# A change to a kernel

A Trainium2 kernel in raw Bass. Each change is traced through the code before it is run; then its result is given, and at the end why.

## The inputs

From the reference program:

~~~python
kernel_name = 'mk_seq_postln_d1_jaxref_r4_1d5d1b'
~~~

The reference program's inputs, by name, type and shape:

~~~text
L0_attn_hidden_states: float32 [4, 512, 512]
L0_attn_Wq: float32 [512, 1024]
L0_attn_Wk: float32 [512, 1024]
L0_attn_Wv: float32 [512, 2048]
L0_attn_Wg: float32 [512, 2048]
L0_attn_Ws: float32 [512, 1024]
L0_attn_Wo: float32 [2048, 512]
L0_attn_g_norm_weight: float32 [128]
L0_ffn_U: float32 [8, 512, 64]
L0_ffn_V: float32 [8, 64, 512]
L0_ffn_W1: float32 [512, 512]
L0_ffn_b1: float32 [512]
L0_ffn_W2: float32 [512, 8]
L0_ffn_b2: float32 [8]
~~~

## The kernel

This version passes the check below. Parts that the changes do not touch are left out, as marked.

~~~python
from contextlib import ExitStack
import concourse.bass as bass
from concourse import mybir
from concourse.alu_op_type import AluOpType as ALU
ACT = mybir.ActivationFunctionType
F32 = mybir.dt.float32
F32R = mybir.dt.float32r
AX_X = mybir.AxisListType.X
P = 128
BANK = 512
B, T, D = 4, 512, 512
H, DK, DV, M = 16, 64, 128, 64
# ... lines 13 to 17 left out
CH = T // P
CELLS = PAIRS * B
VW = 2 * DV
NT = B * CH
KR = K_EXP * R_EXP
class Cell:
    def __init__(self, j, b):
        self.j, self.b = j, b
    def shifted(self, by):
        return Cell(self.j, self.b + by)
# ... lines 28 to 30 left out
    def count(self, per_cell, k=0):
        fixed = per_cell * self.b + k
        return fixed if self.j is None else self.j * (per_cell * B) + fixed
P_USES = ["vg0", "vg1", "wo0", "wo1", "vg2", "vg3", "s", "q", "k", "a0", "a1"]
AHEAD = ("s", "q", "k", "a0", "a1")
def p_turn(cell, use):
# ... lines 37 to 47 left out
    n, before = line[at - 2] if at >= 2 else (None, None)
    return at % 2, None if n is None else (cell.shifted(n - cell.b), before)
class Carried:
    def __init__(self, nc, ctx):
        self.nc = nc
        def sb(name, shape, dt=F32):
            return ctx.enter_context(nc.sbuf_tensor(name, shape, dt))
        def sem(name):
            return ctx.enter_context(nc.semaphore(name))
# ... lines 57 to 73 left out
        with ExitStack() as early:
            def later(name, shape, dt=F32):
                return early.enter_context(nc.sbuf_tensor(name, shape, dt))
            with ExitStack() as turned:
                self.v_raw = turned.enter_context(nc.sbuf_tensor("v_raw", [P, KT, KR], F32))
            ut_lo = later("ut_lo", [P, KT, D], F32R)
            self.u_raw = later("u_raw", [P, KT, D])
            with ExitStack() as split:
                self.w1_raw = split.enter_context(nc.sbuf_tensor("w1_raw", [P, KT, D], F32))
# ... lines 83 to 96 left out
    def prep_high(self, act, n):
        if n % KT == 0:
            act.wait_ge((self.v_in, self.u_in)[n // KT], 16)
        self.nc.scalar.activation(self.prep_part(n, 0), self.prep_raw(n), ACT.Copy).then_inc(self.prep_hi, 1)
    def prep_low(self, pool, n):
# ... lines 102 to 104 left out
        self.nc.gpsimd.tensor_tensor(self.prep_part(n, 1), self.prep_raw(n), self.prep_part(n, 0).bitcast(F32),
                                     ALU.subtract).then_inc(self.prep_lo, 1)
    def w1_high(self, act, kt):
        if kt == 0:
            act.wait_ge(self.w1_in, 16)
        self.nc.scalar.activation(self.w1[0][:, kt, :], self.w1_raw[:, kt, :], ACT.Copy).then_inc(self.w1_hi_done, 1)
    def w1_low(self, pool, kt):
        pool.wait_ge(self.w1_hi_done, kt + 1)
        self.nc.gpsimd.tensor_tensor(self.w1[1][:, kt, :], self.w1_raw[:, kt, :],
                                     self.w1[0][:, kt, :].bitcast(F32), ALU.subtract).then_inc(self.w1_lo_done, 1)
    def w2_high(self, act):
        act.wait_ge(self.w2_in, 16)
        act.wait_ge(self.w2_zeroed, 1)
        self.nc.scalar.activation(self.w2_pad[:, :, 0:K_EXP], self.w2_raw[:], ACT.Copy).then_inc(self.w2_hi_done, 1)
    def w2_low(self, dve):
        dve.wait_ge(self.w2_hi_done, 1)
        self.nc.vector.tensor_tensor(self.w2_pad[:, :, K_EXP:2 * K_EXP], self.w2_raw[:],
                                     self.w2_pad[:, :, 0:K_EXP].bitcast(F32), ALU.subtract).then_inc(self.w2_lo_done, 1)
# ... lines 123 to 137 left out
    def norm1_apply(self, dve, g):
        dve.wait_ge(self.rstd1, g + 1)
        for t in range(CH):
            self.nc.vector.tensor_scalar(self.tile(g, t), self.tile(g, t), self.mv1[:, t, 0:1], self.rs1[:, t:t + 1],
                                         ALU.subtract, ALU.mult).then_inc(self.x1_done, 1)
# ... lines 143 to 148 left out
    def x_high(self, act, g, kt, bank_):
        act.wait_ge(self.x_turned, g * KT + kt + 1)
        self.nc.scalar.activation(self.x1t[0][:, kt, :], bank_[:], ACT.Copy).then_inc(self.x_hi, 1)
    def x_low(self, dve, g, kt, bank_):
        dve.wait_ge(self.x_hi, g * KT + kt + 1)
        self.nc.vector.tensor_tensor(self.x1t[1][:, kt, :], bank_[:], self.x1t[0][:, kt, :].bitcast(F32),
                                     ALU.subtract).then_inc(self.x_lo, 1)
def build(nc, x, XT, Wq, Wk, Wv, Wg, Ws, Wo, g_norm, UT, VT, W1, b1, W2, b2, out):
    with ExitStack() as whole:
# ... lines 158 to 160 left out
        block = whole.enter_context(nc.Block())
# ... lines 162 to 183 left out
def attention(nc, whole, car, x, XT, Wq, Wk, Wv, Wg, Ws, Wo, g_norm, UT, VT, W1, b1, W2, b2):
    acc, ident, minus_half = car.acc, car.ident, car.minus_half
    ctx = ExitStack()
    with ctx:
        def sb(name, shape, dt=F32):
            return ctx.enter_context(nc.sbuf_tensor(name, shape, dt))
        def bank(name):
            return whole.enter_context(nc.psum_tensor(name, [P, BANK], F32))
        def sem(name):
            return whole.enter_context(nc.semaphore(name))
# ... lines 194 to 203 left out
        wvg_hi = sb("wvg_hi", [P, KT, 2 * VW], F32R)
        wvg_lo = sb("wvg_lo", [P, KT, 2 * VW], F32R)
        wo_hi = sb("wo_hi", [P, 7, HALF], F32R)
        wo_lo = sb("wo_lo", [P, 7, HALF], F32R)
        sums = sb("sums", [P, 2, CH, P])
        a21 = sb("a21", [P, 2, P])
        raw = sb("raw", [P, 3, BANK])
        e_t = sb("e_t", [P, 2, T])
        e_tok = sb("e_tok", [P, CH, 4, M])
        k_tok = sb("k_tok", [P, CH - 1, P])
        rz_tok = sb("rz_tok", [P, CH, P])
        hk = sb("hk", [P, CH - 1, P])
        ok = sb("ok", [P, CH, 2, M])
        pz = sb("pz", [P, CH, 2, M])
# ... lines 218 to 228 stand in the diff
        with ExitStack() as product:
            yt_hi = product.enter_context(nc.sbuf_tensor("yt_hi", [P, 2, 3, P], F32R))
            yt_lo = product.enter_context(nc.sbuf_tensor("yt_lo", [P, 2, 3, P], F32R))
            s_hi, s_lo = [None, None], [None, None]
            for half in range(2):
                s_hi[half] = product.enter_context(nc.sbuf_tensor(f"s_hi{half}", [P, CH, P], F32R))
                s_lo[half] = product.enter_context(nc.sbuf_tensor(f"s_lo{half}", [P, CH, P], F32R))
        ww_t = sb("ww_t", [P, CH, 2, P])
        pz_t = sb("pz_t", [P, T])
        rz_t = sb("rz_t", [P, T])
        sb("rest", [P, CH * DV])
        ws_t = sb("ws_t", [P, CH, 2, P])
        causal = sb("causal", [P, P])
        own = sb("own", [P, 2, M])
        gn = sb("gn", [P, 2])
        top = sb("top", [P, 2 * CH])
        esum = sb("esum", [P, 2 * CH])
        esq = sb("esq", [P, 2 * CH])
# ... lines 247 to 253 stand in the diff
        OB = bank("o")
        XB = bank("xb")
        E_BANK, K_BANK, RZ_BANK, Y_BANK, PZ_BANK = TB[0], SB[1], TB[0], (TB[1], TB[0]), TB[1]
        O_BANK = (OB, TB[1])
        C_BANK = TB[0]
        def u_bank(cell):
            return OB if cell.b == CELLS else SB[0]
        x_in = [None] + [sem(f"x_in{b}") for b in range(1, B)]
        x0_in = [sem(f"x0_in{kt}") for kt in range(KT)]
        acc_in = [sem(f"acc_in{b}") for b in range(B)]
        raw_in = [sem(f"raw_in{i}") for i in range(3)]
        gn_in = sem("gn_in")
        w_hi_done = sem("w_hi_done")
        w_lo_done = sem("w_lo_done")
        wo_scaled, wo_summed, wo_hi_done = sem("wo_scaled"), sem("wo_summed"), sem("wo_hi_done")
        a21_done, s_summed, s_hi_done, s_lo_done = sem("a21_done"), sem("s_summed"), sem("s_hi_done"), sem("s_lo_done")
        m1_done, m24_done, m5_done, u2_done, c_done, a_done = (
            sem("m1_done"), sem("m24_done"), sem("m5_done"), sem("u2_done"), sem("c_done"), sem("a_done"))
        m1_read, m24_read, m5_read, u2_read, c_read = (
            sem("m1_read"), sem("m24_read"), sem("m5_read"), sem("u2_read"), sem("c_read"))
# ... lines 274 to 279 stand in the diff
        s_proj, q_proj, k_proj, vg_proj = sem("s_proj"), sem("q_proj"), sem("k_proj"), sem("vg_proj")
        e_turned, k_turned, rz_turned = sem("e_turned"), sem("k_turned"), sem("rz_turned")
        y_turned, pz_turned = sem("y_turned"), sem("pz_turned")
        scores = sem("scores")
        hk_summed, ok_summed, hv_summed = sem("hk_summed"), sem("ok_summed"), sem("hv_summed")
        weights, values = sem("weights"), sem("values")
        s_clipped, e_done, z_done, rz_done = sem("s_clipped"), sem("e_done"), sem("z_done"), sem("rz_done")
        q_done, k_done, v_done, th_done, gate_done = (
            sem("q_done"), sem("k_done"), sem("v_done"), sem("th_done"), sem("gate_done"))
        e_tok_done, k_tok_done, rz_tok_done = sem("e_tok_done"), sem("k_tok_done"), sem("rz_tok_done")
        scores_masked, weights_masked = sem("scores_masked"), sem("weights_masked")
        hk_kept, hv_kept = sem("hk_kept"), sem("hv_kept")
        ok_scaled, top_done, ok_less_top, exp_done = (
# ... lines 293 to 300 stand in the diff
        def tokens(c):
            return slice(c * P, (c + 1) * P)
        def load_piece(sp, J, name, i):
            slot = raw[:, i % 3, :]
            if name == "sqk":
                w = (Ws, Wq, Wk)[i]
                src = w.rearrange("(k p) n -> p k n", p=P)[:, :, bass.ds(J * P, P)]
                sp.dma_start(slot.rearrange("p (k n) -> p k n", k=KT), src).then_inc(raw_in[i % 3], 16)
            elif name == "vg":
                kt = i - 3
                for half, w in ((0, Wv), (1, Wg)):
                    src = w[kt * P:(kt + 1) * P, bass.ds(J * VW, VW)]
                    sp.dma_start(slot[:, half * VW:(half + 1) * VW], src).then_inc(raw_in[i % 3], 16)
            else:
                h = i - 7
                src = Wo[bass.ds(J * VW + h * DV, DV), :]
# ... lines 317 to 329 left out
        X1 = [bank_v0, bank_v1, TB[0], XB]
        def first(cell):
            return cell.j is None and cell.b == 0
        def sync_part(sp):
# ... lines 334 to 351 left out
            for J in range(1, PAIRS):
                for i in range(9):
                    if i == 0:
                        sp.wait_ge(w_lo_done, J * 7)
                    elif i < 3:
# ... lines 357 to 370 left out
        def split_low(pool, J, i):
            pool.wait_ge(w_hi_done, J * 7 + (i + 1))
            nc.gpsimd.tensor_tensor(part(i, 1), raw[:, i % 3, :], part(i, 0).bitcast(F32),
                                    ALU.subtract).then_inc(w_lo_done, 1)
        row_pieces = raw[:, 1, :], raw[:, 2, :]
        row_groups = ((slice(B11, B11 + 1), row_pieces[0][:, 0:HALF]), (slice(B21, B22 + 1), row_pieces[1]),
                      (slice(T1, T2 + 1), sums[:, 0, :, :].rearrange("p a t -> p (a t)")),
                      (slice(T3, T4 + 1), sums[:, 1, :, :].rearrange("p a t -> p (a t)")))
        def row_sums(pool, J):
# ... lines 380 to 384 left out
            nc.gpsimd.tensor_tensor(t[:, 0, :], w1[:, HALF:D], w1[:, 0:HALF], ALU.subtract).then_inc(wo_summed, 1)
            nc.gpsimd.tensor_tensor(t[:, 2, :], w2[:, HALF:D], w1[:, HALF:D], ALU.subtract).then_inc(wo_summed, 1)
            pool.wait_ge(wo_summed, 4 * J + 1)
            nc.gpsimd.tensor_tensor(t[:, 1, :], w2[:, HALF:D], t[:, 0, :], ALU.subtract).then_inc(wo_summed, 1)
            pool.wait_ge(wo_summed, 4 * J + 3)
            nc.gpsimd.tensor_tensor(t[:, 3, :], w2[:, 0:HALF], t[:, 1, :], ALU.subtract).then_inc(wo_summed, 1)
        def row_lows(pool, J):
            for k, (where, src) in enumerate(row_groups):
                pool.wait_ge(wo_hi_done, 4 * J + k + 1)
                nc.gpsimd.tensor_tensor(wo_lo[:, where, :].rearrange("p k n -> p (k n)"), src,
                                        wo_hi[:, where, :].rearrange("p k n -> p (k n)").bitcast(F32),
                                        ALU.subtract).then_inc(wo_lo_done, 1)
        def sums_low(pool, prev, i):
            pool.wait_ge(s_hi_done, prev.count(2, i + 1))
            nc.gpsimd.tensor_tensor(s_lo[i][:], sums[:, i, :, :], s_hi[i][:].bitcast(F32),
                                    ALU.subtract).then_inc(s_lo_done, 1)
        def cell_gpsimd(pool, cell, J=None, wo_J=None, last=False):
            if J is not None:
                for i in range(3):
                    split_low(pool, J, i)
            if last:
# ... lines 406 to 421 stand in the diff
                    car.prep_low(pool, n)
            if wo_J is not None:
                row_sums(pool, wo_J)
            if J is not None:
                for i in range(3, 7):
                    split_low(pool, J, i)
            if wo_J is not None:
                row_lows(pool, wo_J)
            if cell.b == CELLS - 2:
                for kt in range(KT):
                    car.w1_low(pool, kt)
            pool.wait_ge(ovar_done, cell.count(1, 1))
# ... lines 434 to 449 left out
        def split_high(act, J, i, release):
# ... lines 451 to 453 left out
            nc.scalar.activation(part(i, 0), raw[:, i % 3, :], ACT.Copy).then_inc(w_hi_done, 1)
        def rows_scaled(act, J):
            for i in (7, 8):
                wait_landed(act, J, i)
            for piece in row_pieces:
                nc.scalar.activation(piece, piece, ACT.Copy, scale=gn[:, 1:2]).then_inc(wo_scaled, 1)
        def rows_high(act, J, parts=range(4)):
            if 0 in parts:
                act.wait_ge(wo_scaled, 2 * (J + 1))
            if 0 in parts and J > 0:
                act.wait_ge(a_done, B * J)
            for k in parts:
# ... lines 466 to 468 left out
                nc.scalar.activation(wo_hi[:, where, :].rearrange("p k n -> p (k n)"), src,
                                     ACT.Copy).then_inc(wo_hi_done, 1)
# ... lines 471 to 474 left out
        def queries_scalar(act, m):
            bk, _ = p_turn(m.shifted(-1), "q")
            ps = PB[bk]
            act.wait_ge(q_proj, m.count(1, 1))
            scale = float(DK) ** -0.5
            nc.scalar.activation(q_t[:], ps[:], ACT.Copy, scale=scale).then_inc(q_done, 1)
        def keys_scalar(act, m):
            bk, _ = p_turn(m.shifted(-1), "k")
            act.wait_ge(k_proj, m.count(1, 1))
            nc.scalar.activation(k_t[:], PB[bk][:], ACT.Copy).then_inc(k_done, 1)
        def values_scalar(act, cell, c):
            bk, _ = p_turn(cell, f"vg{c}")
            act.wait_ge(vg_proj, cell.count(CH, c + 1))
            nc.scalar.activation(v_tok[:, c, :], PB[bk][:, 0:VW], ACT.Copy).then_inc(v_done, 1)
            if c >= 2 or not first(cell):
# ... lines 490 to 501 stand in the diff
            nc.scalar.activation(a21[:, half, :], Y_BANK[half][:, 3 * P:], ACT.Copy).then_inc(a21_done, 1)
            nc.scalar.activation(yt_hi[:, half, :, :].rearrange("p a t -> p (a t)"), Y_BANK[half][:, 0:3 * P],
                                 ACT.Copy).then_inc(yt_hi_done, 1)
        def sums_high(act, cell, half):
            act.wait_ge(s_summed, cell.shifted(-1).count(8, 4 * half + 4))
            nc.scalar.activation(s_hi[half][:], sums[:, half, :, :], ACT.Copy).then_inc(s_hi_done, 1)
        def x_high(act, b):
            for kt in range(KT):
                act.wait_ge(*((x0_in[kt], 16) if b == 0 else (x_in[b], 16)))
                nc.scalar.activation(xt_hi[b][:, kt, :], acc[:, b * CH + kt, :], ACT.Copy).then_inc(xt_hi_done, 1)
        def cell_scalar(act, cell, J=None, wo_J=None, last=False):
            nxt = cell.shifted(1)
            act.wait_ge(e_turned, cell.count(1, 1))
            nc.scalar.activation(e_tok[:, :, 1:3, :], E_BANK[:].rearrange("p (c h m) -> p c h m", c=CH, h=2),
                                 ACT.Copy).then_inc(e_tok_done, 1)
            act.wait_ge(k_turned, cell.count(1, 1))
            nc.scalar.activation(k_tok[:].rearrange("p c n -> p (c n)"), K_BANK[:, 0:(CH - 1) * P],
                                 ACT.Copy).then_inc(k_tok_done, 1)
            if J is not None:
                for i, used in ((0, s_proj), (1, q_proj), (2, k_proj)):
                    split_high(act, J, i, (used, J * B))
            if wo_J is not None and wo_J > 0:
                rows_scaled(act, wo_J)
            if last:
                for n in (0, 1):
                    car.prep_high(act, n)
            values_scalar(act, cell, 0)
# ... lines 529 to 549 stand in the diff
                x_high(act, 1)
            act.wait_ge(ok_less_top, cell.count(1, 1))
            flat = ok[:].rearrange("p c h m -> p (c h m)")
            nc.scalar.activation(flat, flat, ACT.Exp).then_inc(exp_done, 1)
            if cell.b == 1:
                x_high(act, 3)
            if last:
                for n in range(KT, 2 * KT):
                    car.prep_high(act, n)
            if cell.b == CELLS - 2:
                for kt in range(KT):
# ... lines 561 to 570 stand in the diff
                rows_high(act, 0, (0, 1))
            elif wo_J is not None:
                rows_high(act, wo_J)
            if J is not None:
                for i in range(3, 6):
                    split_high(act, J, i, (vg_proj, J * (B * CH)))
            if not last:
                slots_scalar(act, nxt)
                queries_scalar(act, nxt)
            if J is not None:
                split_high(act, J, 6, (vg_proj, J * (B * CH)))
            if not last:
                keys_scalar(act, nxt)
            if first(cell):
# ... lines 585 to 589 left out
            for h in range(2):
                act.wait_ge(values, cell.count(2, h + 1))
                for c in range(CH):
                    g = c * 2 + h
                    nc.scalar.activation(y[:, c, h, :], O_BANK[h][:, c * DV:(c + 1) * DV],
                                         ACT.Square, accum_out=osq[:, g:g + 1]).then_inc(osq_done, 1)
        def scalar_part(act):
# ... lines 597 to 608 left out
            nc.scalar.activation(gn[:, 1:2], gn[:, 0:1], ACT.Copy, scale=0.5).then_inc(gn_half, 1)
# ... lines 610 to 615 left out
        def slots_vector(dve, m):
            bk, _ = p_turn(m.shifted(-1), "s")
            dve.wait_ge(s_proj, m.count(1, 1))
            nc.vector.tensor_scalar(e_t[:, m.b % 2, :], PB[bk][:], -CLAMP, CLAMP, ALU.max,
                                    ALU.min).then_inc(s_clipped, 1)
        def sums_vector(dve, m):
            dve.wait_ge(e_done, m.count(1, 1))
            e = e_t[:, m.b % 2, :]
            nc.vector.tensor_tensor_scan(rz_t[:], e, e, 0.0, ALU.add, ALU.bypass).then_inc(z_done, 1)
        def inverse_vector(dve, m):
            dve.wait_ge(z_done, m.count(1, 1))
            nc.vector.reciprocal(rz_t[:], rz_t[:]).then_inc(rz_done, 1)
        def scores_kept(dve, m, h):
            bk, _ = p_turn(m.shifted(-1), f"a{h}")
# ... lines 630 to 640 left out
        def gate_vector(dve, cell, c):
            bk, _ = p_turn(cell, f"vg{c}")
            dve.wait_ge(th_done, cell.count(CH, c + 1))
            if c == 0 and not first(cell):
                dve.wait_ge(y_done, cell.count(2 * CH, 0))
            nc.vector.scalar_tensor_tensor(out=gate[:, c, :], in0=th[:, c % 2, :], scalar=1.0,
                                           in1=PB[bk][:, VW:2 * VW], op0=ALU.add,
                                           op1=ALU.mult).then_inc(gate_done, 1)
        def y_vector(dve, prev):
            dve.wait_ge(orstd_done, prev.count(1, 1))
            dve.wait_ge(gate_done, prev.count(CH, CH))
            for c in range(CH):
                for h in range(2):
                    g = c * 2 + h
                    nc.vector.scalar_tensor_tensor(
                        out=y[:, c, h, :], in0=O_BANK[h][:, c * DV:(c + 1) * DV],
                        scalar=orstd[:, g:g + 1], in1=gate[:, c, h * DV:(h + 1) * DV],
                        op0=ALU.mult, op1=ALU.mult).then_inc(y_done, 1)
        def y_low(dve, cell, half):
            prev = cell.shifted(-1)
            dve.wait_ge(yt_hi_done, prev.count(2, half + 1))
            nc.vector.tensor_tensor(yt_lo[:, half, :, :].rearrange("p a t -> p (a t)"), Y_BANK[half][:, 0:3 * P],
                                    yt_hi[:, half, :, :].rearrange("p a t -> p (a t)").bitcast(F32),
                                    ALU.subtract).then_inc(yt_lo_done, 1)
        def y_sums(dve, cell, half, meanwhile=None):
            prev = cell.shifted(-1)
# ... lines 667 to 670 left out
            nc.vector.tensor_tensor(out_[:, S3, :], blk[:, A11, :], a21[:, half, :], ALU.subtract).then_inc(s_summed, 1)
            dve.wait_ge(s_summed, prev.count(8, 4 * half + 1))
            nc.vector.tensor_tensor(out_[:, S2, :], out_[:, S1, :], blk[:, A11, :], ALU.subtract).then_inc(s_summed, 1)
# ... lines 674 to 676 left out
            nc.vector.tensor_tensor(out_[:, S4, :], blk[:, A12, :], out_[:, S2, :], ALU.subtract).then_inc(s_summed, 1)
        def kept(dve, cell, c, summed, done, dst, src, rows_own):
            dve.wait_ge(summed, cell.count(CH - 1, c + 1))
            nc.vector.tensor_tensor(dst, src, rows_own, ALU.mult).then_inc(done, 1)
# ... lines 681 to 683 left out
        def add_m24(dve, cell, i):
            prev = cell.shifted(-1)
# ... lines 686 to 691 left out
        def add_m1(dve, cell):
            prev = cell.shifted(-1)
# ... lines 694 to 697 left out
        def add_m5(dve, cell):
            prev = cell.shifted(-1)
# ... lines 700 to 702 left out
        def add_u2(dve, cell):
            prev = cell.shifted(-1)
# ... lines 705 to 707 left out
        def add_c(dve, cell):
            prev = cell.shifted(-1)
# ... lines 710 to 713 left out
        def add_u3(dve, cell):
            prev = cell.shifted(-1)
            lower = row_tiles(prev)[:, :, 1, :].rearrange("p i (h n) -> p i h n", h=2)
            dve.wait_ge(a_done, prev.count(1, 1))
            dve.wait_ge(m1_read, prev.count(1, 1))
            dve.wait_ge(m5_read, prev.count(1, 1))
            nc.vector.tensor_tensor(lower, u_bank(cell)[:].rearrange("p (i a n) -> p i a n", i=2, a=1).broadcast_to([P, 2, 2, HALF]),
                                    lower, ALU.add).then_inc(added, 1)
        def x_low(dve, b, parts=range(KT)):
            for kt in parts:
                dve.wait_ge(xt_hi_done, b * KT + kt + 1)
                nc.vector.tensor_tensor(xt_lo[b][:, kt, :], acc[:, b * CH + kt, :],
                                        xt_hi[b][:, kt, :].bitcast(F32), ALU.subtract).then_inc(xt_lo_done, 1)
        def cell_vector(dve, cell, last=False):
# ... lines 728 to 739 stand in the diff
            keep_keys(0)
            gate_vector(dve, cell, 1)
            keep_keys(1)
            if not first(cell):
                y_low(dve, cell, 0)
                y_sums(dve, cell, 0, meanwhile=lambda: keep_keys(2))
                y_low(dve, cell, 1)
            else:
                keep_keys(2)
            flat = ok[:].rearrange("p c h m -> p (c h m)")
            groups = ok[:].rearrange("p c h m -> p (c h) m")
            if first(cell):
                x_low(dve, 1, (0, 1))
            dve.wait_ge(ok_summed, cell.count(1, 1))
# ... lines 754 to 756 left out
            if not first(cell):
# ... lines 758 to 760 left out
            if not first(cell):
                y_sums(dve, cell, 1)
            dve.wait_ge(top_done, cell.count(1, 1))
            nc.vector.tensor_tensor(groups, groups,
                                    top[:].rearrange("p (g a) -> p g a", a=1).broadcast_to([P, 2 * CH, M]),
                                    ALU.subtract).then_inc(ok_less_top, 1)
            if first(cell):
                x_low(dve, 1, (2, 3))
            else:
                add_m24(dve, cell, 1)
                add_m1(dve, cell)
            dve.wait_ge(exp_done, cell.count(1, 1))
            nc.vector.tensor_tensor(pz[:].rearrange("p c h m -> p (c h m)"), flat,
                                    rz_tok[:].rearrange("p c n -> p (c n)"), ALU.mult).then_inc(pz_done, 1)
            nc.vector.tensor_reduce(esum[:], groups, AX_X, ALU.add).then_inc(esum_done, 1)
# ... lines 776 to 782 stand in the diff
                x_low(dve, cell.b + 1, (2, 3))
            if not first(cell):
                add_m5(dve, cell)
                add_u2(dve, cell)
# ... lines 787 to 793 stand in the diff
                add_u3(dve, cell)
            if cell.b == 1:
                x_low(dve, 3, (0, 1))
            if cell.b == CELLS - 2:
# ... lines 798 to 813 stand in the diff
            weights_kept(dve, cell, 0)
            weights_kept(dve, cell, 1)
            if last:
                for kt in range(1, KT):
                    car.x_low(dve, 0, kt, X1[kt])
                car.w2_low(dve)
            if not last:
                scores_kept(dve, nxt, 0)
                scores_kept(dve, nxt, 1)
            if first(cell):
                x_low(dve, 2, (0, 1))
            if cell.b == CELLS - 2:
                car.norm1_tile(dve, 0, 2)
                car.norm1_tile(dve, 0, 3)
            dve.wait_ge(osq_done, cell.count(2 * CH, 2 * CH))
            dve.wait_ge(esq_done, cell.count(1, 1))
            nc.vector.scalar_tensor_tensor(out=ovar[:], in0=osq[:], scalar=1.0 / DV, in1=esq[:], op0=ALU.mult,
                                           op1=ALU.add).then_inc(ovar_done, 1)
            if cell.b == CELLS - 2:
                car.norm1_var(dve, 0)
        def vector_part(dve):
# ... lines 835 to 840 stand in the diff
            nc.vector.memset(own[0:M, 0, :], 1.0).then_inc(own_done, 1)
            nc.vector.memset(own[M:P, 1, :], 1.0).then_inc(own_done, 1)
            m = Cell(None, 0)
            x_low(dve, 0)
            slots_vector(dve, m)
            sums_vector(dve, m)
            inverse_vector(dve, m)
            dve.wait_ge(const_done, 2)
            scores_kept(dve, m, 0)
            scores_kept(dve, m, 1)
            dve.wait_ge(own_done, 6)
            cell_vector(dve, m)
            for n in range(1, CELLS):
# ... lines 854 to 865 left out
        def split_product(out_, terms, done=None):
            n = len(terms)
            for k, ((lh, ll), (rh, rl)) in enumerate(terms):
# ... lines 869 to 872 left out
        def feature_proj(pe, m, i, done, between=None):
            bk, before = p_turn(m.shifted(-1), "sqk"[i])
            wait_read(pe, p_read, before)
            b = m.batch
            if first(m):
# ... lines 878 to 887 left out
                for kt in range(KT):
                    if i == 0:
                        pe.wait_ge(xt_lo_done, kt + 1)
                    mm = nc.tensor.matmul(PB[bk][:], wsqk_hi[:, i, kt, :], xt_lo[b][:, kt, :], start=False,
                                          stop=(kt == KT - 1))
                mm.then_inc(done, 1)
# ... lines 894 to 900 left out
        def token_proj(pe, cell, c):
            bk, before = p_turn(cell, f"vg{c}")
            wait_read(pe, p_read, before)
            if c == 0 and first(cell):
                for kt in range(KT):
# ... lines 906 to 909 left out
                    mm = nc.tensor.matmul(PB[bk][:], xt_lo[0][:, kt, 0:P], wvg_hi[:, kt, :], start=False, stop=last_pass)
                mm.then_inc(vg_proj, 1)
                return
            if c == 0 and cell.batch == 0 and not first(cell):
# ... lines 914 to 918 left out
        def turned(bank_, blocks, done):
            for i, blk in enumerate(blocks):
# ... lines 921 to 926 left out
        def row_product(out_, left, which, right, begin, done):
            hi, lo = left
            nc.tensor.matmul(out_, hi[:, which, :], wo_hi[:, right, :], start=begin, stop=True, skip_group_check=True)
            nc.tensor.matmul(out_, hi[:, which, :], wo_lo[:, right, :], start=False, stop=True, skip_group_check=True)
            mm = nc.tensor.matmul(out_, lo[:, which, :], wo_hi[:, right, :], start=False, stop=True, skip_group_check=True)
            if done is not None:
                mm.then_inc(done, 1)
        def rows_first(pe, cell):
            prev = cell.shifted(-1)
# ... lines 936 to 958 left out
        def rows_second(pe, cell):
            prev = cell.shifted(-1)
# ... lines 961 to 966 left out
        def rows_third(pe, cell):
            prev = cell.shifted(-1)
# ... lines 969 to 974 left out
        def head_blocks(banks, keys, queries, done):
            for c in range(CH):
                t = tokens(c)
                for h, own_rows in enumerate((slice(0, DK), slice(DK, P))):
                    mm = nc.tensor.matmul(banks[h][:, t], keys[own_rows, t], queries[own_rows, t],
                                          start=(c == 0), stop=True, skip_group_check=True)
                    if c == CH - 1:
                        mm.then_inc(done, 1)
        def scores_ahead(pe, m):
            pe.wait_ge(q_done, m.count(1, 1))
            pe.wait_ge(k_done, m.count(1, 1))
            head_blocks([PB[p_turn(m.shifted(-1), use)[0]] for use in ("a0", "a1")], k_t, q_t, scores)
        def slots_turned(pe, cell):
            pe.wait_ge(e_done, cell.count(1, 1))
            turned(E_BANK, [e_t[:, cell.b % 2, tokens(c)] for c in range(CH)], e_turned)
        def cell_tensor(pe, cell, last=False):
            nxt = cell.shifted(1)
            e = e_t[:, cell.b % 2, :]
            if not first(cell):
                slots_turned(pe, cell)
            turned(K_BANK, [k_t[:, tokens(c)] for c in range(CH - 1)], k_turned)
# ... lines 996 to 1003 stand in the diff
            pe.wait_ge(k_tok_done, cell.count(1, 1))
            running_keys(0)
            pe.wait_ge(rz_done, cell.count(1, 1))
            turned(RZ_BANK, [rz_t[:, tokens(c)] for c in range(CH)], rz_turned)
            if not first(cell):
                turned_y(pe, cell, 0)
# ... lines 1010 to 1019 stand in the diff
                    pe.wait_ge(hk_kept, cell.count(CH - 1, c))
                    nc.tensor.matmul(o, q_t[:, tokens(c)], hk[:, c - 1, :], start=True, stop=False)
                nc.tensor.matmul(o.rearrange("p (h m) -> p h m", h=2), ws_t[:, c, 0, :], e_tok[:, c, 1:4:2, :],
                                 start=(c == 0), stop=False)
# ... lines 1024 to 1060 stand in the diff
                car.x_turn(pe, 0, 1, X1[1])
                pe.wait_ge(c_read, cell.count(1, 0))
                car.x_turn(pe, 0, 2, X1[2])
            pe.wait_ge(pz_t_done, cell.count(1, 1))
            pe.wait_ge(k_tok_done, cell.count(1, 1))
            pe.wait_ge(added, cell.count(1, 0))
            head_blocks(SB, e, pz_t, weights)
            pe.wait_ge(hv_kept, cell.count(CH - 1, CH - 1))
            if last:
                car.x_turn(pe, 0, 3, X1[3])
            for c in range(1, CH):
# ... lines 1072 to 1078 stand in the diff
            pe.wait_ge(weights_masked, cell.count(2, 2))
            for h in range(2):
                for c in range(CH):
                    mm = nc.tensor.matmul(O_BANK[h][:, c * DV:(c + 1) * DV], ww_t[:, c, h, :],
                                          v_tok[:, c, h * DV:(h + 1) * DV],
                                          start=False, stop=True, skip_group_check=True)
                mm.then_inc(values, 1)
        def tensor_part(pe):
            pe.wait_ge(const_done, 1)
            def keep_warm(n):
                for _ in range(n):
                    nc.tensor.transpose(TB[1][:, 0:P], ident[:], ident[:])
            m = Cell(None, 0)
# ... lines 1092 to 1111 left out
        def tail_sums_low(pool):
            sums_low(pool, Cell(None, CELLS - 1), 0)
            sums_low(pool, Cell(None, CELLS - 1), 1)
# ... lines 1115 to 1149 left out
        stage.hidden_banks, stage.turn_banks = [SB[0], SB[1], XB, OB], [bank_v0, bank_v1]
        stage.weight_banks = [TB[1], TB[0]]
        return stage
def experts(nc, whole, car, att, out):
# ... lines 1154 to 1156 left out
    ctx = ExitStack()
    with ctx:
        def sb(name, shape, dt=F32):
            return ctx.enter_context(nc.sbuf_tensor(name, shape, dt))
        def sem(name):
            return whole.enter_context(nc.semaphore(name))
# ... lines 1163 to 1186 left out
        NORM2 = ([slice(0, CH)], [slice(t, t + 1) for t in range(CH)])
# ... lines 1188 to 1194 left out
        def gpsimd_part(pool):
            for g in range(1, G + 1):
                if 1 < g < G:
                    car.norm1_rstd(pool, g)
                for n in range(KT):
                    pool.wait_ge(h_hi_done, (g - 1) * KT + n + 1)
                    nc.gpsimd.tensor_tensor(ht_lo[:, n, :], ht[:, n, :], ht_hi[:, n, :].bitcast(F32),
                                            ALU.subtract).then_inc(h_lo_done, 1)
# ... lines 1203 to 1208 left out
                for i, tiles in enumerate(NORM2[g == G]):
# ... lines 1210 to 1213 left out
        def scalar_part(act):
            act.wait_ge(car.small_in, 16 * (KT + 1))
            def hidden(g, n):
# ... lines 1217 to 1219 left out
                nc.scalar.activation(ht_hi[:, n, :], ht[:, n, :], ACT.Copy).then_inc(h_hi_done, 1)
            def group(g, last):
# ... lines 1222 to 1232 left out
                nc.scalar.activation(lt[:], logit_banks(g)[0][:], ACT.Copy).then_inc(lt_done, 1)
                act.wait_ge(a_less_top, g + 1)
                nc.scalar.activation(alpha[:], alpha[:], ACT.Exp).then_inc(a_exp, 1)
                for kind, k in PE_TURNS:
                    if kind == "w":
                        act.wait_ge(w_turned, g * CH + k + 1)
                        nc.scalar.activation(wt_hi[:, k, :, :].rearrange("p a t -> p (a t)"),
                                             WT[k % 2][:], ACT.Copy).then_inc(w_hi, 1)
                    elif not last:
# ... lines 1242 to 1244 left out
        def vector_part(dve):
# ... lines 1246 to 1262 left out
            def norm2(g, i, tiles):
                dve.wait_ge(rstd2, g + i + 1)
                for t in range(tiles.start, tiles.stop):
                    nc.vector.tensor_scalar(tile(g, t), tile(g, t), mv2[:, t, 0:1], rs2[:, t:t + 1],
                                            ALU.subtract, ALU.mult).then_inc(x2_done, 1)
            def group(g, last):
# ... lines 1269 to 1284 left out
                nc.vector.tensor_tensor(alpha[:], alpha[:],
                                        a_top[:].rearrange("p (t a) -> p t a", a=1).broadcast_to([P, CH, K_EXP]),
                                        ALU.subtract).then_inc(a_less_top, 1)
# ... lines 1288 to 1302 left out
                def w_low(k):
                    dve.wait_ge(w_hi, g * CH + k + 1)
                    nc.vector.tensor_tensor(wt_lo[:, k, :, :].rearrange("p a t -> p (a t)"), WT[k % 2][:],
                                            wt_hi[:, k, :, :].rearrange("p a t -> p (a t)").bitcast(F32),
                                            ALU.subtract).then_inc(w_lo, 1)
# ... lines 1308 to 1312 left out
                if last:
                    w_low(2)
                    for t, tiles in enumerate(NORM2[1]):
# ... lines 1316 to 1333 left out
        def tensor_part(pe):
            def split_product(out_, terms, done):
                n = len(terms)
                for k, ((lh, ll), (rh, rl)) in enumerate(terms):
# ... lines 1338 to 1341 left out
            def tokens(t):
                return slice(t * P, (t + 1) * P)
            def blocks(bank_, blks, done):
                for i, blk in enumerate(blks):
                    mm = nc.tensor.transpose(bank_[:, tokens(i)], blk, ident[:])
                mm.then_inc(done, 1)
# ... lines 1348 to 1353 left out
            def group(g, last):
# ... lines 1355 to 1377 left out
                for n in range(KT):
                    pe.wait_ge(h_lo_done, g * KT + n + 1)
                    nc.tensor.matmul(logit_banks(g)[0][:], w2_pad[:, n, :], ht_hi[:, n, :], start=(n == 0), stop=False)
                    mm = nc.tensor.matmul(logit_banks(g)[0][:], w2_pad[:, n, :], ht_lo[:, n, :], start=False, stop=(n == KT - 1))
                mm.then_inc(logits_t, 1)
                def turn_one(i):
# ... lines 1384 to 1392 left out
                    elif not last:
# ... lines 1394 to 1459 left out
~~~

## The check

Each version is built for the chip and then run in the instruction-level simulator with its race detector on. The run must end, and the outputs must be finite and agree with the reference within bounds. A version can fail by a data race, a semaphore race, a deadlock, NaN or inf, wrong values, a read of memory that it has not written, or a refusal by the build. The simulator fills memory that was never written with NaN and refuses most reads of bytes that still belong to an earlier tile.

## Change 1, to the kernel above

~~~diff
--- before.py
+++ after.py
@@ -218,11 +218,7 @@
         v_tok = sb("v_tok", [P, CH, VW])
         gate = sb("gate", [P, CH, VW])
         th = sb("th", [P, 2, VW])
-        e_tok_hi = sb("e_tok_hi", [P, CH - 1, P], F32R)
-        e_tok_lo = sb("e_tok_lo", [P, CH - 1, P], F32R)
-        with ExitStack() as early:
-            v_hi = early.enter_context(nc.sbuf_tensor("v_hi", [P, CH - 1, VW], F32R))
-            v_lo = early.enter_context(nc.sbuf_tensor("v_lo", [P, CH - 1, VW], F32R))
+        hv = sb("hv", [P, CH - 1, VW])
         y = sb("y", [P, CH, 2, DV])
         k_t = sb("k_t", [P, T])
         q_t = sb("q_t", [P, T])
@@ -247,7 +243,6 @@
         osq = sb("osq", [P, 2 * CH])
         ovar = sb("ovar", [P, 2 * CH])
         orstd = sb("orstd", [P, 2 * CH])
-        hv = sb("hv", [P, CH - 1, DV])
         PB = [bank("p0"), bank("p1")]
         TB = [bank("t0"), bank("t1")]
         SB = [bank("s0"), bank("s1")]
@@ -274,6 +269,7 @@
         wo_lo_done = sem("wo_lo_done")
         const_done = sem("const_done")
         own_done = sem("own_done")
+        xb_zeroed = sem("xb_zeroed")
         gn_half = sem("gn_half")
         xt_hi_done = sem("xt_hi_done")
         xt_lo_done = sem("xt_lo_done")
@@ -293,8 +289,6 @@
             sem("ok_scaled"), sem("top_done"), sem("ok_less_top"), sem("exp_done"))
         pz_done, esum_done, esq_done = sem("pz_done"), sem("esum_done"), sem("esq_done")
         pz_t_done = sem("pz_t_done")
-        e_tok_hi_done, e_tok_lo_done = sem("e_tok_hi_done"), sem("e_tok_lo_done")
-        v_hi_done, v_lo_done = sem("v_hi_done"), sem("v_lo_done")
         osq_done, ovar_done, orstd_done = sem("osq_done"), sem("ovar_done"), sem("orstd_done")
         y_done, yt_hi_done, yt_lo_done = sem("y_done"), sem("yt_hi_done"), sem("yt_lo_done")
         added = sem("added")
@@ -406,16 +400,7 @@
                 car.norm1_rstd(pool, 0)
             if not first(cell):
                 sums_low(pool, cell.shifted(-1), 0)
-            pool.wait_ge(e_tok_hi_done, cell.count(1, 1))
-            nc.gpsimd.tensor_tensor(e_tok_lo[:].rearrange("p c (h m) -> p c h m", h=2), e_tok[:, 0:CH - 1, 1:3, :],
-                                    e_tok_hi[:].rearrange("p c (h m) -> p c h m", h=2).bitcast(F32),
-                                    ALU.subtract).then_inc(e_tok_lo_done, 1)
-            for c in range(CH - 1):
-                if c == 1 and not first(cell):
-                    sums_low(pool, cell.shifted(-1), 1)
-                pool.wait_ge(v_hi_done, cell.count(CH - 1, c + 1))
-                nc.gpsimd.tensor_tensor(v_lo[:, c, :], v_tok[:, c, :], v_hi[:, c, :].bitcast(F32),
-                                        ALU.subtract).then_inc(v_lo_done, 1)
+                sums_low(pool, cell.shifted(-1), 1)
             if last:
                 pool.wait_ge(car.x1_done, CH)
                 for n in range(KT):
@@ -490,12 +475,9 @@
                 act.wait_ge(gate_done, cell.count(CH, c - 1))
             nc.scalar.activation(th[:, c % 2, :], PB[bk][:, VW:2 * VW], ACT.Tanh,
                                  scale=0.5).then_inc(th_done, 1)
-        def values_high(act, cell, c):
-            act.wait_ge(v_done, cell.count(CH, c + 1))
-            nc.scalar.activation(v_hi[:, c, :], v_tok[:, c, :], ACT.Copy).then_inc(v_hi_done, 1)
-        def slots_high(act):
-            nc.scalar.activation(e_tok_hi[:].rearrange("p c (h m) -> p c h m", h=2), e_tok[:, 0:CH - 1, 1:3, :],
-                                 ACT.Copy).then_inc(e_tok_hi_done, 1)
+        def keep_values(act, cell, c):
+            act.wait_ge(hv_summed, cell.count(CH - 1, c + 1))
+            nc.scalar.activation(hv[:, c, :], XB[:, P:P + VW], ACT.Copy).then_inc(hv_kept, 1)
         def y_high(act, cell, half):
             prev = cell.shifted(-1)
             act.wait_ge(y_turned, prev.count(2, half + 1))
@@ -529,21 +511,16 @@
             if last:
                 for n in (2, 3):
                     car.prep_high(act, n)
-            if first(cell):
-                act.wait_ge(e_tok_done, 1)
-                slots_high(act)
-                values_high(act, cell, 0)
             values_scalar(act, cell, 1)
             act.wait_ge(rz_turned, cell.count(1, 1))
             nc.scalar.activation(rz_tok[:].rearrange("p c n -> p (c n)"), RZ_BANK[:], ACT.Copy).then_inc(rz_tok_done, 1)
             if not first(cell):
                 y_high(act, cell, 0)
+            keep_values(act, cell, 0)
+            if not first(cell):
                 y_high(act, cell, 1)
                 sums_high(act, cell, 0)
-                act.wait_ge(ok_summed, cell.count(1, 1))
-                slots_high(act)
-                values_high(act, cell, 0)
-            values_high(act, cell, 1)
+            keep_values(act, cell, 1)
             if not first(cell):
                 sums_high(act, cell, 1)
             if first(cell):
@@ -561,10 +538,10 @@
                     car.w1_high(act, kt)
                 car.w2_high(act)
             values_scalar(act, cell, 2)
-            values_high(act, cell, 2)
             values_scalar(act, cell, 3)
             act.wait_ge(pz_turned, cell.count(1, 1))
             nc.scalar.activation(pz_t[:], PZ_BANK[:], ACT.Copy).then_inc(pz_t_done, 1)
+            keep_values(act, cell, 2)
             if wo_J == 0:
                 rows_scaled(act, wo_J)
             if wo_J == 0:
@@ -728,12 +705,6 @@
             nxt = cell.shifted(1)
             if not first(cell):
                 y_vector(dve, cell.shifted(-1))
-            def keep_values(c):
-                dve.wait_ge(hv_summed, cell.count(CH - 1, c + 1))
-                for h in range(2):
-                    rows_own = slice(h * M, (h + 1) * M)
-                    copied = nc.vector.tensor_copy(hv[rows_own, c, :], XB[rows_own, P + h * DV:P + (h + 1) * DV])
-                copied.then_inc(hv_kept, 1)
             def keep_keys(c):
                 kept(dve, cell, c, hk_summed, hk_kept, hk[:, c, :], XB[:, 0:P], own[:])
             gate_vector(dve, cell, 0)
@@ -776,7 +747,6 @@
             dve.wait_ge(esum_done, cell.count(1, 1))
             nc.vector.scalar_tensor_tensor(out=esq[:], in0=esum[:], scalar=EPS, in1=esum[:], op0=ALU.mult,
                                            op1=ALU.mult).then_inc(esq_done, 1)
-            keep_values(0)
             if not last:
                 gate_vector(dve, cell, 2)
             if 0 < cell.b < B - 1:
@@ -787,7 +757,6 @@
             if last:
                 car.norm1_apply(dve, 0)
                 gate_vector(dve, cell, 2)
-            keep_values(1)
             gate_vector(dve, cell, 3)
             if not first(cell):
                 add_c(dve, cell)
@@ -798,16 +767,9 @@
                 dve.wait_ge(added, CELLS - B + 1)
                 car.norm1_tile(dve, 0, 0)
                 car.norm1_tile(dve, 0, 1)
-            if first(cell):
-                slots_vector(dve, nxt)
-                keep_values(2)
-                sums_vector(dve, nxt)
-                inverse_vector(dve, nxt)
-            else:
-                keep_values(2)
             if last:
                 car.x_low(dve, 0, 0, X1[0])
-            elif not first(cell):
+            else:
                 slots_vector(dve, nxt)
                 sums_vector(dve, nxt)
                 inverse_vector(dve, nxt)
@@ -835,6 +797,7 @@
             nc.vector.memset(ident[:], 0.0).then_inc(own_done, 1)
             nc.vector.memset(causal[:], 1.0).then_inc(own_done, 1)
             nc.vector.memset(own[:], 0.0).then_inc(own_done, 1)
+            nc.vector.memset(XB[:], 0.0).then_inc(xb_zeroed, 1)
             nc.vector.memset(e_tok[:], 0.0).then_inc(own_done, 1)
             nc.vector.memset(car.w2_pad[:].bitcast(F32), 0.0).then_inc(car.w2_zeroed, 1)
             dve.wait_ge(own_done, 4)
@@ -996,8 +959,21 @@
             def running_keys(c):
                 if c > 0:
                     pe.wait_ge(hk_kept, cell.count(CH - 1, c))
-                nc.tensor.matmul(XB[:, 0:P], k_tok[:, c, :], e_tok[:, c, 1:3, :].rearrange("p h m -> p (h m)"),
-                                 start=(c == 0), stop=True, skip_group_check=True).then_inc(hk_summed, 1)
+                elif first(cell):
+                    pe.wait_ge(xb_zeroed, 1)
+                for h in range(2):
+                    mm = nc.tensor.matmul(XB[h * DK:(h + 1) * DK, h * M:(h + 1) * M], k_tok[:, c, h * DK:(h + 1) * DK],
+                                          e_tok[:, c, 1 + h, :], start=(c == 0), stop=True, skip_group_check=True)
+                mm.then_inc(hk_summed, 1)
+            def running_values(c):
+                pe.wait_ge(v_done, cell.count(CH, c + 1))
+                pe.wait_ge(hk_kept, cell.count(CH - 1, min(c + 2, CH - 1)))
+                if c > 0:
+                    pe.wait_ge(hv_kept, cell.count(CH - 1, c))
+                for h in range(2):
+                    mm = nc.tensor.matmul(XB[h * M:(h + 1) * M, P + h * DV:P + (h + 1) * DV], e_tok[:, c, 1 + h, :],
+                                          v_tok[:, c, h * DV:(h + 1) * DV], start=False, stop=True, skip_group_check=True)
+                mm.then_inc(hv_summed, 1)
             token_proj(pe, cell, 0)
             token_proj(pe, cell, 1)
             pe.wait_ge(e_tok_done, cell.count(1, 1))
@@ -1010,10 +986,13 @@
             running_keys(1)
             pe.wait_ge(scores_masked, cell.count(2, 2))
             for c in range(CH):
+                if c == 2:
+                    running_values(0)
                 if c == 2 and not first(cell):
                     pe.wait_ge(rz_tok_done, cell.count(1, 1))
                     turned_y(pe, cell, 1)
                 if c == 2:
+                    pe.wait_ge(hv_kept, cell.count(CH - 1, 1))
                     running_keys(2)
                 o = OB[:, c * P:(c + 1) * P]
                 if c > 0:
@@ -1024,37 +1003,23 @@
                 mm = nc.tensor.matmul(o.rearrange("p (h m) -> p h m", h=2), ws_t[:, c, 1, :], e_tok[:, c, 0:3:2, :],
                                       start=False, stop=True)
             mm.then_inc(ok_summed, 1)
+            running_values(1)
             if not first(cell):
                 rows_first(pe, cell)
-            def running_values(c):
-                pe.wait_ge(v_lo_done, cell.count(CH - 1, c + 1))
-                if c > 0:
-                    pe.wait_ge(hv_kept, cell.count(CH - 1, c))
-                else:
-                    pe.wait_ge(e_tok_lo_done, cell.count(1, 1))
-                    pe.wait_ge(hk_kept, cell.count(CH - 1, CH - 1))
-                parts = ((e_tok_hi, v_hi), (e_tok_hi, v_lo), (e_tok_lo, v_hi))
-                for i, (e_part, v_part) in enumerate(parts):
-                    mm = nc.tensor.matmul(XB[:, P:P + VW], e_part[:, c, :], v_part[:, c, :],
-                                          start=(c == 0 and i == 0), stop=True, skip_group_check=True)
-                mm.then_inc(hv_summed, 1)
             token_proj(pe, cell, 2)
-            running_values(0)
             if not first(cell):
                 rows_second(pe, cell)
             token_proj(pe, cell, 3)
-            running_values(1)
             if not first(cell):
                 rows_third(pe, cell)
             pe.wait_ge(pz_done, cell.count(1, 1))
             turned(PZ_BANK, [pz[:, c, :, :].rearrange("p h m -> p (h m)") for c in range(CH)], pz_turned)
+            running_values(2)
             if not last:
                 feature_proj(pe, nxt, 0, s_proj)
-                running_values(2)
                 feature_proj(pe, nxt, 1, q_proj)
                 feature_proj(pe, nxt, 2, k_proj)
             else:
-                running_values(2)
                 pe.wait_ge(gate_done, cell.count(CH, CH - 1))
                 car.x_turn(pe, 0, 0, X1[0])
                 pe.wait_ge(gate_done, cell.count(CH, CH))
@@ -1072,7 +1037,7 @@
                 for h in range(2):
                     rows_own = slice(h * M, (h + 1) * M)
                     nc.tensor.matmul(O_BANK[h][:, c * DV:(c + 1) * DV], pz_t[rows_own, tokens(c)],
-                                     hv[rows_own, c - 1, :], start=(c == 1), stop=True, skip_group_check=True)
+                                     hv[rows_own, c - 1, h * DV:(h + 1) * DV], start=(c == 1), stop=True, skip_group_check=True)
             if not last:
                 scores_ahead(pe, nxt)
             pe.wait_ge(v_done, cell.count(CH, CH))
~~~

### Trace

1. The hunks in order.
   - SBUF: `e_tok_hi`, `e_tok_lo`, `v_hi` and `v_lo` go. `hv` widens to `[P, CH - 1, VW]` and moves to their place.
   - Semaphores: `xb_zeroed` is new, and four hi/lo semaphores go.
   - Pool: the low parts of `e_tok` and `v_tok` go, and `sums_low(…, 1)` follows `sums_low(…, 0)`.
   - ACT: `keep_values` copies `XB[:, P:P + VW]` into `hv`. The high splits and a wait on `ok_summed` go.
   - DVE: its three `keep_values` calls go. `slots_vector`, `sums_vector` and `inverse_vector` take one path. `XB` gets a memset.
   - PE: `running_keys` becomes two 64-column products. `running_values` becomes two fp32 products with `start=False`, placed earlier. The last reader takes `hv[rows_own, c - 1, h * DV:(h + 1) * DV]`.

2. Space and layout. The removed `e_tok_hi` and `e_tok_lo` are 3·128·4 = 1536 bytes each, 3072 together. The new `hv` is 3·256·4 = 3072 bytes, so `y` keeps its start. The old `hv` of 1536 bytes at the end disappears, so the total shrinks. `v_hi` and `v_lo` lay over `y` and `k_t`, and that alias disappears.

3. Overlays of `product`. From its start: `yt_hi` 0–3 KiB, `yt_lo` 3–6, `s_hi0` 6–8, `s_lo0` 8–10, `s_hi1` 10–12, `s_lo1` 12–14. Over them lie `ww_t` 0–4, `pz_t` 4–6, `rz_t` 6–8, `rest` 8–10 and `ws_t` 10–14. Does the dropped ACT wait on `ok_summed` let `sums_high(act, cell, 1)` overwrite `ws_t` while the `OB` products read it? `keep_values(act, cell, 1)` precedes it and waits for `hv_summed` at 2 in this cell. That count comes from `running_values(1)`, which PE issues after `mm.then_inc(ok_summed, 1)`. The Trainium skill's TensorE page says matmuls start and complete in program order, so all `ws_t` reads are over. `s_lo[1]` waits for `s_hi_done` at 2, after that same point.

4. The other direction: `sums_vector(dve, nxt)` writes `rz_t` over `s_hi0`, now without a preceding `hv_summed` wait on DVE. `slots_vector` waits for `s_proj` of `nxt`, issued by PE after `rows_third`, and `sums_vector` waits for `e_done` behind it. The PE reads of `s_hi0` are complete. `pz_t` over `yt_lo` waits for `pz_turned`, also behind `rows_third`. `sums_high(0)` over `rz_t` follows ACT's `rz_turned` wait.

5. Written-bits in `XB`. Keys use columns 0–127 and values use 128–383, all in one 512-column bank. `running_keys(0)` with h=0 has `start=True` on partitions 0–63 and clears the whole bank in quadrants 0 and 1. With h=1 it clears quadrants 2 and 3 only, so it spares h=0's bits. `running_values(0)` with `start=False` then finds clear bits in columns 128–383 and overwrites. Trips 1 and 2 accumulate. `running_keys(1)` and `(2)` use `start=False` and clear nothing. The next cell's `running_keys(0)` clears again, so no sum leaks from cell to cell.

6. Off-diagonal blocks. `keep_keys` reads all of `XB[:, 0:P]` and `keep_values` all of columns 128–383, although PE writes diagonal blocks only. Who writes the rest? `nc.vector.memset(XB[:], 0.0)`, a 4-byte write and legal for DVE in PSUM. `pe.wait_ge(xb_zeroed, 1)` stands before the first `running_keys` product. ACT and DVE come after it through `hv_summed` and `hk_summed`. Zero times `own` is zero, and the last product reads only diagonal blocks of `hv`. The memset does not touch `own_done`, so its counts of 4 and 6 stand.

7. `XB` bank conflicts in a middle cell, counts relative to the cell. `running_values(0)` waits for `hk_kept` at min(2,3)=2, so DVE has finished `keep_keys(1)`. ACT reads; PE's next `XB` write, `running_keys(2)`, waits for `hv_kept` at 1. `keep_keys(2)` reads after `hk_summed` at 3. `running_values(1)` waits for `hk_kept` at 3 and `hv_kept` at 1. `running_values(2)` waits for `hv_kept` at 2. The next cell's `running_keys(0)` and the last cell's `X1[3]`, which is `XB`, both follow the wait for `hv_kept` at 3. No two engines meet in the bank.

8. Is there a cycle around `running_keys(2)`? PE needs ACT's `keep_values(0)`. ACT gets there after `values_scalar` 0 and 1, `rz_turned` and `y_high(0)`, whose `y_turned` at 1 PE issued before the `OB` loop. `running_values(0)` needs `hk_kept` at 2, and DVE reaches `keep_keys(1)` after gates 0 and 1. DVE's `keep_keys(2)` sits inside `y_sums(0)`; ACT's `sums_high(0)`, which waits for `s_summed` at 4, stands after `keep_values(0)`. So the chain is hv_kept 1, running_keys(2), keep_keys(2), s_summed 4, sums_high(0), and it does not close on itself.

9. Then ACT waits in `keep_values(1)`. PE issues `running_values(1)` before `rows_first`, needing `hk_kept` 3, `hv_kept` 1 and `v_done` 2, all reached. DVE's `y_sums(1)` needs no later ACT step than `y_high(1)`. `running_values(2)` needs `v_done` 3 from `values_scalar(2)`, which ACT issues before its `pz_turned` wait. `keep_values(2)` stands after that wait, matching PE's order.

10. First cell: DVE may stop in `x_low(dve, 1, (0, 1))` for ACT's `x_high(act, 1)`, behind `keep_values(1)`. DVE has by then issued all three `keep_keys`, so PE can produce `hv_summed` 2. In the last cell, ACT's `values_scalar(3)` needs two gates, both before `norm1_apply`. Neither end blocks.

11. Operands. `e_tok[:, c, 1 + h, :]` is [128, 64] and `v_tok` [128, 128], giving [64, 128]; keys give [64, 64]. Output partitions start at 0 or 64, which are legal column tiles, and the TensorE page allows tile concurrency with a single increment on the last matmul. The final product contracts 64 rows of `pz_t` and `hv`. Shapes agree, and all data operands are fp32.

12. Lifetimes. `e_tok` and `v_tok` are now read by `running_values(2)`. ACT rewrites them only after the next cell's `e_turned` and `vg_proj`, later on PE. `hv` slot 0 is rewritten after the next `hv_summed`, behind the old readers. Whether a left-out line puts `XB` to another use inside a cell is not printed. The old `running_values(0)` began in `XB` after `rows_first` with no wait but `hk_kept` for its reader, which argues against such a use.

13. Weighing: no fault was found. The riskiest new access is `sums_high(…, 1)` writing over `ws_t` without its old wait, closed by `act.wait_ge(hv_summed, …)` in `keep_values(act, cell, 1)`. Next is `start=False` on the first values product, closed by the bank-wide clear in `running_keys(0)`. The left-out row products keep some doubt. The forecast is that the version passes.

Verdict before the run: it passes the check (chance of passing: 85 in 100).

### Result

The version passed the check. It also gave the right result on a Trainium2 chip.

## Why change 1 passed

A near version failed with a data race:

~~~text
PsumBankConflict: PSUM bank conflict (core 0): DVE READ(xb) and the earlier PE WRITE(xb) both use PSUM bank 7, partitions 0-31, and nothing orders them: the earlier instruction is PE instruction #106 and engine DVE is only synchronized with PE instructions through #105.
Prior Instruction I-6539 :  PE Matmult wait:S[v_done]>=1 out=[dt.float32@xb_set+128:[[512, 64], [1, 128]]] in=[dt.float32@v_tok_set:[[1024, 128], [1, 128]], dt.float32@e_tok_set+64:[[1024, 128], [1, 64]]] start_tensor_calc=False stop_tensor_calc=True tile_size=(128, 64) tile_position=(0, 0) 
[cut]
~~~

From that version to this one:

~~~diff
--- before.py
+++ after.py
@@ -513,9 +513,10 @@
                     car.prep_high(act, n)
             values_scalar(act, cell, 1)
-            keep_values(act, cell, 0)
             act.wait_ge(rz_turned, cell.count(1, 1))
             nc.scalar.activation(rz_tok[:].rearrange("p c n -> p (c n)"), RZ_BANK[:], ACT.Copy).then_inc(rz_tok_done, 1)
             if not first(cell):
                 y_high(act, cell, 0)
+            keep_values(act, cell, 0)
+            if not first(cell):
                 y_high(act, cell, 1)
                 sums_high(act, cell, 0)
@@ -967,4 +968,5 @@
             def running_values(c):
                 pe.wait_ge(v_done, cell.count(CH, c + 1))
+                pe.wait_ge(hk_kept, cell.count(CH - 1, min(c + 2, CH - 1)))
                 if c > 0:
                     pe.wait_ge(hv_kept, cell.count(CH - 1, c))
@@ -978,5 +980,4 @@
             pe.wait_ge(k_tok_done, cell.count(1, 1))
             running_keys(0)
-            running_values(0)
             pe.wait_ge(rz_done, cell.count(1, 1))
             turned(RZ_BANK, [rz_t[:, tokens(c)] for c in range(CH)], rz_turned)
@@ -987,9 +988,10 @@
             for c in range(CH):
                 if c == 2:
-                    running_values(1)
+                    running_values(0)
                 if c == 2 and not first(cell):
                     pe.wait_ge(rz_tok_done, cell.count(1, 1))
                     turned_y(pe, cell, 1)
                 if c == 2:
+                    pe.wait_ge(hv_kept, cell.count(CH - 1, 1))
                     running_keys(2)
                 o = OB[:, c * P:(c + 1) * P]
@@ -1002,4 +1004,5 @@
                                       start=False, stop=True)
             mm.then_inc(ok_summed, 1)
+            running_values(1)
             if not first(cell):
                 rows_first(pe, cell)
~~~

The easiest place to break is bank `XB`. PE accumulates keys and values in it, DVE reads the keys in `keep_keys`, and ACT reads the values in `keep_values`. Different columns give no protection: the rule, from the PSUM skill page and matched by the message, goes by bank and 32-partition quadrant.

The line that keeps it right is `pe.wait_ge(hk_kept, cell.count(CH - 1, min(c + 2, CH - 1)))`. For c = 0, 1, 2 it asks for 2, 3, 3 key reads done. The waits on `hv_kept` do the same for ACT's reads, among them the one before `running_keys(2)`.

The near version issued `running_values(0)` directly after `running_keys(0)`, with only `v_done` before it. The message shows that product: `wait:S[v_done]>=1`, output at `xb_set+128`, bank 7, partitions 0-31. DVE was synchronized only through PE #105, likely the last key product, while the values product is #106. The DVE read is likely `keep_keys(0)`, which waits for `hk_summed` alone.

Here `running_values(0)` stands at c == 2, behind `running_keys(1)`, so the count of 2 can be reached. At the old place the same wait would have stood before `running_keys(1)`, whose read supplies the second count, and PE would have blocked (not run).

The trace in hindsight. The forecast was right. Step 7 decided it: its counts of 2, 3 and 1 for the waits on `hk_kept` and `hv_kept` recount correctly, and they cover the conflict that the near version hit. Steps 8 to 10 close the blocking that these added waits could cause.



Step 12 rests on left-out lines for other uses of `XB` inside a cell, and step 9 on the unprinted row products and sums. The pass settles those doubts for this version. Step 13 ranked the `ws_t` overlay as riskiest; the near run shows the `XB` ordering broken instead, which step 7 had closed.

To carry over. When a PSUM product is moved or added in a bank that another engine reads, check that each write waits for the latest read of that bank, even at other columns, and that the awaited read depends on nothing PE issues later.
